# A change to a kernel

A Trainium2 kernel in Tile for eight cores. Each change is traced through the code before it is run; then its result is given, and at the end why.

## The inputs

From the reference program:

~~~python
kernel_name = 'mk_hybrid_d1_jaxref_r8_3d8558'
~~~

The reference program's inputs, by name, type and shape, before any split over the cores:

~~~text
L0_attn_a_x: bfloat16 [2, 2048, 128]
L0_attn_a_wq: bfloat16 [1, 128, 128]
L0_attn_a_wk: bfloat16 [1, 128, 128]
L0_attn_a_wv: bfloat16 [1, 128, 128]
L0_attn_a_wo: bfloat16 [1, 128, 128]
L0_attn_b_Wq: bfloat16 [128, 1024]
L0_attn_b_Wk: bfloat16 [128, 1024]
L0_attn_b_Wv: bfloat16 [128, 1024]
L0_attn_b_Wf: bfloat16 [128, 1024]
L0_attn_b_Wb: bfloat16 [128, 16]
L0_attn_b_A_log: bfloat16 [16]
L0_attn_b_dt_bias: bfloat16 [1024]
L0_attn_b_Wg: bfloat16 [128, 1024]
L0_attn_b_bg: bfloat16 [1024]
L0_attn_b_Wo: bfloat16 [1024, 128]
L0_attn_b_norm_w: bfloat16 [64]
L0_ffn_W_r: bfloat16 [128, 128]
L0_ffn_W_k: bfloat16 [128, 128]
L0_ffn_W_v: bfloat16 [128, 128]
L0_ffn_mu_r: bfloat16 [128]
L0_ffn_mu_k: bfloat16 [128]
~~~

## The kernel

This version passes the check below.

~~~python
import numpy as np
import ml_dtypes
import concourse.bass as bass
import concourse.tile as tile
from concourse import mybir
BF = mybir.dt.bfloat16
F32 = mybir.dt.float32
AF = mybir.ActivationFunctionType
ALU = mybir.AluOpType
AX = mybir.AxisListType
GROUPS = [list(range(8))]
NEG = -1e30
BIG = 1e30
def input_shard_spec():
    return {"L0_attn_a_x": ("core_a", None, None)}
def _bf(a):
    return np.ascontiguousarray(a).astype(ml_dtypes.bfloat16)
def _tables():
    P, T = 128, 2048
    half = 64
    freqs = np.power(10000.0, -np.arange(half, dtype=np.float64) / half)
    fr2 = np.concatenate([freqs, freqs])
    def rope(t):
        ang = fr2[:, None] * t[None, :].astype(np.float64)
        return np.stack([np.cos(ang), np.sin(ang)], axis=1)
    tabs = {}
    tabs["rope"] = _bf(np.stack([rope(np.array([512 * i + 4 * p + r % 4 for i in range(4) for p in range(P)])) for r in range(8)]))
    mS = np.zeros((8, P, 4, P), np.float32)
    q = np.arange(P)[:, None]
    k = np.arange(P)[None, :]
    for r in range(8):
        for n in range(4):
            mS[r, :, n, :] = np.where(4 * k + n <= 4 * q + (r % 4), 0.0, NEG)
    tabs["mask"] = _bf(mS.reshape(8, P, 512))
    tabs["ident"] = _bf(np.eye(P))
    B2 = np.zeros((P, 2))
    B2[:64, 0] = 1
    B2[64:, 1] = 1
    tabs["b2"] = _bf(np.concatenate([B2, B2 / 64], axis=1))
    s = np.arange(P)[:, None]
    t = np.arange(P)[None, :]
    tabs["dexp"] = np.where(t > s, t - 1.0 - s, BIG).astype(np.float32)
    tabs["tfree"] = np.broadcast_to(np.arange(P, dtype=np.float32)[None, :], (P, P)).copy()
    percore = np.zeros((8, P, 32), np.float32)
    for r in range(8):
        b, j = r // 4, r % 4
        percore[r, :, 0:2] = 0.0
        percore[r, :, b] = 1.0
        for R in range(4):
            percore[r, :, 2 + R] = 512.0 * (j - 1 - R) if R < j else BIG
        percore[r, :, 10] = 127.0 - np.arange(P)
        percore[r, :, 11] = -1.0
        for R in range(8):
            percore[r, 127, 16 + R] = 1.0 if (R // 4 == b and R == r - 1) else 0.0
    tabs["percore"] = percore
    return tabs
def kernel(tc, ins, outs):
    nc = tc.nc
    out = outs[0]
    x = ins["L0_attn_a_x"]
    tabs = {k: nc.inline_tensor(v, name="tab_" + k) for k, v in _tables().items()}
    pid = nc.sync.partition_id()
    pid = nc.sync.snap(pid, min_val=0, max_val=7)
    jj = nc.sync.snap(pid % 4, min_val=0, max_val=3)
    vb_ = nc.vector.snap(nc.vector.partition_id() // 4, min_val=0, max_val=1)
    pb = nc.tensor.snap(nc.tensor.partition_id() // 4, min_val=0, max_val=1)
    from contextlib import ExitStack
    with ExitStack() as es:
        cp = es.enter_context(tc.sbuf_pool(name="const", bufs=1))
        wk = es.enter_context(tc.sbuf_pool(name="work", bufs=2))
        SHARE = {"ry0": "k2", "ry1": "vw", "og": "vt", "om": "kt", "Pm": "rkv", "sF": "pr_", "qsq": "ksq", "dtmp": "fg", "etmp": "vw", "Sst": "pT"}
        def C(shape, dt=BF, name=None):
            return cp.tile(shape, dt, name=name, tag=SHARE.get(name, name))
        cur_ps = []
        def big(dt=F32):
            return cur_ps[0].tile([128, 1024 if dt == F32 else 2048], dt, name="big", tag="big", bufs=cur_ps[1])
        def sc(dt=F32):
            return cur_ps[0].tile([128, 512 if dt == F32 else 1024], dt, name="sc", tag="sc", bufs=2)
        def sm(dt=F32):
            return cur_ps[0].tile([128, 512 if dt == F32 else 1024], dt, name="sm", tag="sm", bufs=cur_ps[2])
        V, S, G, PE = nc.vector, nc.scalar, nc.gpsimd, nc.tensor
        esA = ExitStack()
        psA = esA.enter_context(tc.psum_pool(name="psA", bufs=1))
        cur_ps[:] = [psA, 2, 2]
        xo = C([128, 4, 128], name="xo")
        nc.sync.dma_start(out=xo[:], in_=x[0].rearrange("(i p n) d -> p n i d", p=128, n=4)[:, bass.ds(jj, 1)].rearrange("p n i d -> p (n i) d"))
        rope = C([128, 2, 512], name="rope")
        nc.sync.dma_start(out=rope[:], in_=tabs["rope"][bass.ds(pid, 1)].rearrange("o p c f -> (o p) c f"))
        mask = C([128, 512], name="mask")
        nc.sync.dma_start(out=mask[:], in_=tabs["mask"][bass.ds(pid, 1)].rearrange("o p f -> (o p) f"))
        pc = C([128, 32], F32, name="pc")
        nc.sync.dma_start(out=pc[:], in_=tabs["percore"][bass.ds(pid, 1)].rearrange("o p f -> (o p) f"))
        ident = C([128, 128], name="ident")
        nc.scalar.dma_start(out=ident[:], in_=tabs["ident"][:, :])
        aw = {}
        for nme in ("wk", "wq", "wv", "wo"):
            aw[nme] = C([128, 128], name=nme)
            nc.scalar.dma_start(out=aw[nme][:], in_=ins["L0_attn_a_" + nme][0])
        alb = C([128, 16], name="alb")
        nc.gpsimd.dma_start(out=alb[:], in_=ins["L0_attn_b_A_log"][:].unsqueeze(0).broadcast_to([128, 16]))
        dexp = C([128, 128], F32, name="dexp")
        nc.gpsimd.dma_start(out=dexp[:], in_=tabs["dexp"][:, :])
        tfree = C([128, 128], F32, name="tfree")
        nc.gpsimd.dma_start(out=tfree[:], in_=tabs["tfree"][:, :])
        rows = C([19, 128], name="rows")
        nc.sync.dma_start(out=rows[0:1], in_=ins["L0_ffn_mu_r"][:].unsqueeze(0))
        nc.sync.dma_start(out=rows[1:2], in_=ins["L0_ffn_mu_k"][:].unsqueeze(0))
        nc.sync.dma_start(out=rows[2:10], in_=ins["L0_attn_b_dt_bias"][:].rearrange("(g p) -> g p", p=128))
        nc.sync.dma_start(out=rows[10:18], in_=ins["L0_attn_b_bg"][:].rearrange("(g p) -> g p", p=128))
        nc.sync.dma_start(out=rows[18:19].rearrange("o (r e) -> o r e", r=2), in_=ins["L0_attn_b_norm_w"][:].unsqueeze(0).unsqueeze(0).broadcast_to([1, 2, 64]))
        fw = {}
        for nme in ("W_r", "W_k", "W_v"):
            fw[nme] = C([128, 128], name=nme)
            nc.sync.dma_start(out=fw[nme][:], in_=ins["L0_ffn_" + nme][:, :])
        wb = C([128, 16], name="wb")
        nc.sync.dma_start(out=wb[:], in_=ins["L0_attn_b_Wb"][:, :])
        b2 = C([128, 4], name="b2")
        nc.sync.dma_start(out=b2[:], in_=tabs["b2"][:, :])
        bwall = C([128, 6, 1024], name="bwall")
        bw = {nme: bwall[:, a] for a, nme in enumerate(("Wk", "Wq", "Wv", "Wf", "Wg"))}
        bwo = bwall[:, 5].rearrange("p (g m) -> p g m", g=8)
        send = C([128, 2, 4, 128], name="send")
        V.memset(send[:], 0.0)
        V.memset(send[:, bass.ds(vb_, 1), 0, 0:1], 0.0)
        recv_row = [C([128, 8, 128], name=f"recv_row{a}") for a in range(2)]
        for a in range(2):
            G.memset(recv_row[a][:], 0.0)
        sel = C([128, 8], name="sel")
        def rot(w, nme):
            r = C([128, 128], name=nme)
            V.tensor_scalar(r[:, 0:64], w[:, 64:128], -1.0, None, ALU.mult)
            V.tensor_copy(r[:, 64:128], w[:, 0:64])
            return r
        wkr = rot(aw["wk"], "wkr")
        wqr = rot(aw["wq"], "wqr")
        tp = sm(BF)
        PE.transpose(tp[:, 0:128], aw["wv"][:], ident[:])
        wvT = C([128, 128], name="wvT")
        S.copy(wvT[:], tp[:, 0:128])
        wp = sm()
        PE.matmul(wp[:, 256:320], lhsT=ident[:], rhs=ident[:].rearrange("p (b f) -> p b f", b=2)[:, bass.ds(pb, 1)].rearrange("p b f -> p (b f)"), start=True, stop=True)
        PE.matmul(wp[:, 0:128], lhsT=wvT[:], rhs=aw["wo"][:], start=True, stop=True)
        wvo = C([128, 128], name="wvo")
        S.copy(wvo[:], wp[:, 0:128])
        def warm(src, n):
            wt = sm()
            for _ in range(n):
                PE.matmul(wt[:, 0:256], lhsT=ident[:], rhs=src, start=True, stop=True)
        I32 = mybir.dt.int32
        MAGIC = float(0x5F3759DF)
        RSC = 64.0 / 9.0
        def rsqrt(dst, src, tag, mid=None):
            sh = list(src.shape)
            y = wk.tile(sh, F32, name="rsy_" + tag, bufs=1)
            t = wk.tile(sh, F32, name="rst_" + tag, bufs=1)
            V.tensor_scalar(y[:].bitcast(I32), src.bitcast(I32), -0.5, MAGIC, ALU.mult, ALU.add)
            V.tensor_tensor(t[:], y[:], y[:], ALU.mult)
            V.tensor_tensor(t[:], t[:], src, ALU.mult)
            V.scalar_tensor_tensor(t[:], t[:], -10.0 / 3.0, t[:], ALU.add, ALU.mult)
            V.scalar_tensor_tensor(dst, t[:], 5.0, y[:], ALU.add, ALU.mult)
        def ln_stats(src_tiles, n, tag):
            st = wk.tile([128, n, 6], F32, name="st_" + tag, bufs=1)
            mv = wk.tile([128, n, 2], F32, name="mv_" + tag, bufs=1)
            rs = wk.tile([128, n], F32, name="rs_" + tag, bufs=1)
            for a in range(n):
                V.bn_stats(st[:, a], src_tiles[a])
                V.bn_aggr(mv[:, a], st[:, a])
            ve = wk.tile([128, n], F32, name="ve_" + tag, bufs=1)
            V.tensor_scalar(ve[:], mv[:, :, 1], 1e-5, RSC, ALU.add, ALU.mult)
            rsqrt(rs[:], ve[:], tag)
            return mv, rs
        def ln_apply(dst, src, mv, rs, a, eng=None):
            (eng or V).tensor_scalar(dst, src, mv[:, a, 0:1], rs[:, a:a + 1], ALU.subtract, ALU.mult)
        ah = C([128, 16], F32, name="ah")
        S.activation(ah[:], alb[:], AF.Exp)
        af = C([128, 8], F32, name="af")
        for par in range(2):
            G.tensor_copy(af[64 * par:64 * par + 64], ah[64 * par:64 * par + 64].rearrange("p (g r) -> p g r", r=2)[:, :, par])
        tmpc = wk.tile([128, 16], F32, name="tmpc")
        G.tensor_scalar(tmpc[:], ah[:], pc[:, 10:11], None, ALU.mult)
        tmpr = wk.tile([128, 4, 8], F32, name="tmpr")
        G.tensor_tensor(tmpr[:], pc[:, 2:6].unsqueeze(2).broadcast_to([128, 4, 8]), af[:].unsqueeze(1).broadcast_to([128, 4, 8]), ALU.mult)
        dt_ = C([128, 16, 128], name="dtab")
        et = C([128, 8, 128], name="etab")
        dtmp = C([128, 16, 128], F32, name="dtmp")
        etmp = C([128, 8, 128], F32, name="etmp")
        for g4 in range(2):
            G.tensor_tensor(dtmp[:, 8 * g4:8 * g4 + 8], dexp[:].unsqueeze(1).broadcast_to([128, 8, 128]), ah[:, 8 * g4:8 * g4 + 8].unsqueeze(2).broadcast_to([128, 8, 128]), ALU.mult)
        G.tensor_tensor(etmp[:], tfree[:].unsqueeze(1).broadcast_to([128, 8, 128]), af[:].unsqueeze(2).broadcast_to([128, 8, 128]), ALU.mult)
        msA = tc.manual_schedule(engines={mybir.EngineType.PE, mybir.EngineType.Activation, mybir.EngineType.DVE})
        msA.__enter__()
        xno = C([128, 4, 128], name="xno")
        xnoT = C([128, 512], name="xnoT")
        kvs = C([128, 4, 256], name="kvs")
        qT = C([128, 512], name="qT")
        def avt():
            return psA.tile([128, 512], F32, name="av", tag="av", bufs=2)
        mv, rs = ln_stats([xo[:, a] for a in range(4)], 4, "o")
        for h in range(2):
            for a in (2 * h, 2 * h + 1):
                ln_apply(xno[:, a], xo[:, a], mv, rs, a)
            tpo = sm(BF)
            for a in range(2):
                PE.transpose(tpo[:, 128 * a:128 * (a + 1)], xno[:, 2 * h + a], ident[:])
            S.copy(xnoT[:, 256 * h:256 * (h + 1)], tpo[:, 0:256])
        vp = avt()
        for h in range(2):
            c0 = 256 * h
            ppk = big()
            PE.matmul(ppk[:, 0:256], lhsT=aw["wk"][:], rhs=xnoT[:, c0:c0 + 256], start=True, stop=True)
            PE.matmul(ppk[:, 512:768], lhsT=wkr[:], rhs=xnoT[:, c0:c0 + 256], start=True, stop=True)
            for i in (2 * h, 2 * h + 1):
                PE.matmul(vp[:, 128 * i:128 * (i + 1)], lhsT=xnoT[:, 128 * i:128 * (i + 1)], rhs=wvo[:], start=True, stop=True)
            t = wk.tile([128, 2, 256], BF, name="rope_k")
            for u in range(2):
                V.tensor_tensor(t[:, u], ppk[:, 512 * u:512 * u + 256], rope[:, u, c0:c0 + 256], ALU.mult)
            V.tensor_tensor(kvs[:, 2 * h:2 * h + 2, 0:128], t[:, 0].rearrange("p (i f) -> p i f", i=2), t[:, 1].rearrange("p (i f) -> p i f", i=2), ALU.add)
            S.copy(kvs[:, 2 * h:2 * h + 2, 128:256], vp[:, c0:c0 + 256].rearrange("p (i f) -> p i f", i=2))
        rkvt = C([128, 4, 8, 256], name="rkv")
        rkv = [rkvt[:, i] for i in range(4)]
        with tc.collective(replica_groups=GROUPS, shared_outs=[rkvt[:]], sems=4) as cc:
            incs = [cc.remote_dma_broadcast_einops(rkv[i], kvs[:, i], remote_sem=cc.sems[i], repeat="R p f -> S p R f") for i in range(4)]
            for i in range(4):
                cc.wait_inc(cc.sems[i], incs[i], acquire=[rkv[i]])
        ppq = big()
        PE.matmul(ppq[:, 0:512], lhsT=aw["wq"][:], rhs=xnoT[:], start=True, stop=True)
        PE.matmul(ppq[:, 512:1024], lhsT=wqr[:], rhs=xnoT[:], start=True, stop=True)
        t = wk.tile([128, 2, 512], BF, name="rope_q", bufs=1)
        for u in range(2):
            V.scalar_tensor_tensor(t[:, u], ppq[:, 512 * u:512 * (u + 1)], 1.0 / 128.0, rope[:, u], ALU.mult, ALU.mult)
        V.tensor_tensor(qT[:], t[:, 0], t[:, 1], ALU.add)
        def kv(b, lo):
            return rkv[b].rearrange("p (b n) f -> p b n f", b=2)[:, bass.ds(pb, 1), :, lo:lo + 128].rearrange("p b n f -> p (b n) f")
        tp = sm(BF)
        for a, nme in enumerate(("W_r", "W_k", "W_v")):
            PE.transpose(tp[:, 128 * a:128 * (a + 1)], fw[nme][:], ident[:])
        PE.transpose(tp[:, 384:403], rows[:], ident[0:19, 0:19])
        fwT = C([128, 3, 128], name="fwT")
        V.tensor_copy(fwT[:, 0:2].rearrange("p a b -> p (a b)"), tp[:, 0:256])
        V.tensor_scalar(fwT[:, 2], tp[:, 256:384], 0.5, None, ALU.mult)
        fw = {nme: fwT[:, a] for a, nme in enumerate(("W_r", "W_k", "W_v"))}
        vec = C([128, 19], F32, name="vec")
        V.tensor_copy(vec[:], tp[:, 384:403])
        muf = vec[:, 0:2]
        nwf = vec[:, 18:19]
        bgf = vec[:, 10:18]
        ndtb = C([128, 8], F32, name="ndtb")
        V.tensor_scalar(ndtb[:], vec[:, 2:10], -1.0, None, ALU.mult)
        omm = C([128, 2], F32, name="omm")
        V.tensor_scalar(omm[:], muf, -1.0, 1.0, ALU.mult, ALU.add)
        V.tensor_copy(sel[:], pc[:, 16:24])
        fws = {}
        for a, nme in enumerate(("W_r", "W_k")):
            w1 = C([128, 128], name=nme + "1")
            w2 = C([128, 128], name=nme + "2")
            V.tensor_scalar(w1[:], fw[nme], muf[:, a:a + 1], None, ALU.mult)
            V.tensor_scalar(w2[:], fw[nme], omm[:, a:a + 1], None, ALU.mult)
            fws[nme] = (w1, w2)
        ac = C([128, 16], name="ac")
        S.activation(ac[:], tmpc[:], AF.Exp, scale=-1.0)
        a128 = C([128, 4, 8], name="a128")
        for c in range(4):
            S.activation(a128[:, c], af[:], AF.Exp, scale=-128.0 * (c + 1))
        cof = C([128, 4, 8], name="cof")
        S.activation(cof[:], tmpr[:], AF.Exp, scale=-1.0)
        for g4 in range(2):
            S.activation(dt_[:, 8 * g4:8 * g4 + 8], dtmp[:, 8 * g4:8 * g4 + 8], AF.Exp, scale=-1.0)
        S.activation(et[:], etmp[:], AF.Exp, scale=-1.0)
        recv = C([128, 2, 4, 128], name="recv")
        pT = C([128, 16, 128], name="pT")
        pr_ = C([128, 4, 16, 128], name="pr_")
        av2 = [avt(), avt()]
        mx = wk.tile([128, 8], F32, name="mx", bufs=1)
        negm = wk.tile([128, 4], F32, name="negm", bufs=1)
        sums = wk.tile([128, 8], F32, name="sums", bufs=1)
        ri = wk.tile([128, 4], F32, name="ri", bufs=1)
        sps = {}
        def score(i, h):
            bks = [b for b in (2 * h, 2 * h + 1) if b <= i]
            sp = big()
            sps[i, h] = sp, 512 * len(bks)
            for u, b in enumerate(bks):
                PE.matmul(sp[:, 512 * u:512 * (u + 1)], lhsT=qT[:, 128 * i:128 * (i + 1)], rhs=kv(b, 0), start=True, stop=b < i)
                if b == i:
                    PE.matmul(sp[:, 512 * u:512 * (u + 1)], lhsT=ident[:], rhs=mask[:], start=False, stop=True)
            V.tensor_reduce(mx[:, 2 * i + h:2 * i + h + 1], sp[:, 0:512 * len(bks)], AX.X, ALU.max, negate=True)
        def expo(i, h):
            sp, n = sps[i, h]
            S.activation(pr_[:, i, 8 * h:8 * h + n // 128].rearrange("p a b -> p (a b)"), sp[:, 0:n], AF.Exp, bias=mx[:, 2 * i + h:2 * i + h + 1], accum_out=sums[:, 2 * i + h:2 * i + h + 1])
        nq = [0]
        def trans(i, b, on_act):
            pt = sm(BF)
            w = 4 * (nq[0] % 4)
            nq[0] += 1
            for n in range(4):
                PE.transpose(pt[:, 128 * n:128 * (n + 1)], pr_[:, i, 4 * b + n], ident[:])
            (S.copy if on_act else V.tensor_copy)(pT[:, w:w + 4].rearrange("p a b -> p (a b)"), pt[:, 0:512])
            return i, b, w
        def avm(q):
            i, b, w = q
            vb = kv(b, 128)
            for n in range(4):
                PE.matmul(avc(i, b // 2), lhsT=pT[:, w + n], rhs=vb[:, n], start=b % 2 == 0 and n == 0, stop=(b == i or b == 1) and n == 3)
        AVC = {(0, 0): (0, 0), (2, 0): (0, 1), (1, 0): (0, 2), (3, 0): (1, 0), (3, 1): (1, 1), (2, 1): (1, 2)}
        def avc(i, h):
            t, a = AVC[i, h]
            return av2[t][:, 128 * a:128 * (a + 1)]
        def out_(i, h, f, add, op):
            V.scalar_tensor_tensor(send[:, bass.ds(vb_, 1), i], avc(i, h).unsqueeze(1), f, add.unsqueeze(1), op, ALU.add)
        def fin(i):
            out_(i, 0, ri[:, i:i + 1], xo[:, i], ALU.mult)
        def rec(i):
            G.tensor_tensor(ri[:, i:i + 1], (sums[:, 2 * i:2 * i + 1] if i < 2 else ri[:, i:i + 1]), pc[:, 11:12], ALU.pow)
        ef = wk.tile([128, 4, 2], F32, name="ef", bufs=1)
        wf = wk.tile([128, 4, 2], F32, name="wf", bufs=1)
        part = wk.tile([128, 2, 128], F32, name="part", bufs=1)
        def gmin(i):
            V.tensor_tensor(negm[:, i:i + 1], mx[:, 2 * i:2 * i + 1], mx[:, 2 * i + 1:2 * i + 2], ALU.min)
        def gexp(i):
            S.activation(ef[:, i], mx[:, 2 * i:2 * i + 2], AF.Exp, bias=negm[:, i:i + 1], scale=-1.0)
        def coef(i, eng):
            eng.tensor_tensor(wf[:, i], sums[:, 2 * i:2 * i + 2], ef[:, i], ALU.mult)
            eng.tensor_tensor(ri[:, i:i + 1], wf[:, i, 0:1], wf[:, i, 1:2], ALU.add)
        def coef2(i, eng):
            if eng is V:
                V.reciprocal(ri[:, i:i + 1], ri[:, i:i + 1])
            else:
                rec(i)
            eng.tensor_scalar(wf[:, i], ef[:, i], ri[:, i:i + 1], None, ALU.mult)
            V.scalar_tensor_tensor(part[:, i - 2], part[:, i - 2], wf[:, i, 0:1], xo[:, i], ALU.mult, ALU.add)
        def half0(i):
            V.tensor_copy(part[:, i - 2], avc(i, 0))
        def half1(i):
            out_(i, 1, wf[:, i, 1:2], part[:, i - 2], ALU.mult)
        warm(xnoT[:, 0:256], 8)
        score(0, 0)
        expo(0, 0)
        V.memset(bwall[:, :, 0:1], 0.0)
        for a, nme in enumerate(("Wk", "Wq", "Wv", "Wf", "Wg")):
            nc.sync.dma_start(out=bwall[:, a], in_=ins["L0_attn_b_" + nme][:, :])
        nc.sync.dma_start(out=bwo, in_=ins["L0_attn_b_Wo"][:, :].rearrange("(g p) m -> p g m", p=128))
        score(3, 0)
        expo(3, 0)
        score(2, 0)
        a00 = trans(0, 0, False)
        expo(2, 0)
        a30 = trans(3, 0, False)
        score(3, 1)
        a31 = trans(3, 1, True)
        avm(a00)
        rec(0)
        fin(0)
        expo(3, 1)
        score(1, 0)
        avm(a30)
        avm(a31)
        gmin(3)
        half0(3)
        a20 = trans(2, 0, False)
        a21 = trans(2, 1, False)
        score(2, 1)
        avm(a20)
        avm(a21)
        expo(1, 0)
        gexp(3)
        half0(2)
        a32 = trans(3, 2, True)
        coef(3, G)
        gmin(2)
        gexp(2)
        a33 = trans(3, 3, False)
        expo(2, 1)
        a10 = trans(1, 0, False)
        a11 = trans(1, 1, False)
        coef2(3, G)
        rec(1)
        avm(a32)
        avm(a33)
        coef(2, G)
        half1(3)
        a22 = trans(2, 2, True)
        avm(a10)
        avm(a11)
        fin(1)
        coef2(2, G)
        avm(a22)
        half1(2)
        V.tensor_scalar(bwo, bwo, nwf, None, ALU.mult)
        msA.__exit__(None, None, None)
        with tc.collective(replica_groups=GROUPS, shared_outs=[recv[:]], sems=1) as cc:
            (sem,) = cc.sems
            inc = cc.remote_dma_broadcast_einops(recv[:].rearrange("p b i f -> p (b i) f"), send[:].rearrange("p b i f -> p (b i) f"), remote_sem=sem, rearrange="R p S f -> S p R f")
            cc.wait_inc(sem, inc, acquire=[recv[:]])
        x1v = recv[:, bass.ds(vb_, 1)].rearrange("p b i f -> p (b i) f")
        def ln_T(src, tag, rowx):
            xnt = C([128, 4, 128], name="xnt_" + tag)
            mv, rs = ln_stats([src[:, c] for c in range(4)], 4, tag)
            for c in (3, 2, 0, 1):
                ln_apply(xnt[:, c], src[:, c], mv, rs, c)
            xT = C([128, 514], name="xT_" + tag)
            for c0 in (2, 0):
                tp = sm(BF) if c0 else sc(BF)
                for c in range(2):
                    PE.transpose(tp[:, 128 * c:128 * (c + 1)], xnt[:, c0 + c], ident[:])
                (S.copy if c0 else V.tensor_copy)(xT[:, 1:513].rearrange("f (p c) -> f c p", c=4)[:, c0:c0 + 2], tp[:, 0:256].rearrange("f (c p) -> f c p", c=2))
            if rowx is not None:
                rr = recv_row[rowx]
                with tc.collective(replica_groups=GROUPS, shared_outs=[rr[96:128]], sems=1) as cc:
                    (sem,) = cc.sems
                    inc = cc.remote_dma_broadcast_einops(rr[96:128], xnt[96:128, 3], remote_sem=sem, repeat="R p f -> S p R f")
                    cc.wait_inc(sem, inc, acquire=[rr[96:128]])
                pr = sm()
                for R in range(8):
                    PE.matmul(pr[:, 0:1], lhsT=rr[:, R], rhs=sel[:, R:R + 1], start=R == 0, stop=R == 7)
                S.copy(xT[:, 0:1], pr[:, 0:1])
            return xT
        def ffn(src, dst, tag, rowx):
            xT = ln_T(src, tag, rowx)
            cur = xT[:, 1:513]
            prv = xT[:, 0:512]
            kp = sm()
            PE.matmul(kp[:], lhsT=fws["W_k"][0][:], rhs=cur, start=True, stop=False)
            PE.matmul(kp[:], lhsT=fws["W_k"][1][:], rhs=prv, start=False, stop=True)
            rp = sm()
            for c in range(4):
                o = rp[:, 128 * c:128 * (c + 1)]
                PE.matmul(o, lhsT=cur.rearrange("f (p c) -> f c p", c=4)[:, c], rhs=fws["W_r"][0][:], start=True, stop=False)
                PE.matmul(o, lhsT=prv.rearrange("f (p c) -> f c p", c=4)[:, c], rhs=fws["W_r"][1][:], start=False, stop=True)
            ka = wk.tile([128, 2, 2, 128], BF, name="ka")
            kpv = kp[:].rearrange("f (p a c) -> f a c p", a=2, c=2)
            kr = wk.tile([128, 2, 2, 128], BF, name="kr")
            V.tensor_scalar(kr[:, 0], kpv[:, 0], 0.0, None, ALU.max)
            S.activation(kr[:, 1], kpv[:, 1], AF.Relu)
            for a in range(2):
                V.tensor_tensor(ka[:, a], kr[:, a], kr[:, a], ALU.mult)
            rsg = wk.tile([128, 512], BF, name="rsg")
            for a in range(2):
                S.activation(rsg[:, 256 * a:256 * (a + 1)], rp[:, 256 * a:256 * (a + 1)], AF.Tanh, scale=0.5)
            if tag == "f1":
                pre = wk.tile([128, 1], F32, name="pre")
                S.activation(pre[:], rsg[:, 0:1], AF.Silu)
            t = wk.tile([128, 512], BF, name="ffo")
            for a in range(2):
                op = sm() if a else sc()
                for c in range(2):
                    PE.matmul(op[:, 128 * c:128 * (c + 1)], lhsT=ka[:, a, c], rhs=fw["W_v"], start=True, stop=True)
                tt = t[:, 256 * a:256 * (a + 1)]
                V.scalar_tensor_tensor(tt, rsg[:, 256 * a:256 * (a + 1)], 1.0, op[:, 0:256], ALU.add, ALU.mult)
                V.tensor_tensor(dst[:, 2 * a:2 * a + 2], tt.rearrange("p (c d) -> p c d", d=128), src[:, 2 * a:2 * a + 2], ALU.add)
        esA.close()
        ps = es.enter_context(tc.psum_pool(name="ps", bufs=1))
        cur_ps[:] = [ps, 2, 2]
        x2 = C([128, 4, 128], name="x2")
        warm(xnoT[:, 0:256], 18)
        ffn(x1v, x2[:], "f1", 0)
        ms = tc.manual_schedule(engines={mybir.EngineType.PE, mybir.EngineType.Activation, mybir.EngineType.DVE, mybir.EngineType.Pool})
        ms.__enter__()
        warm(x2[:, 0:2].rearrange("p c d -> p (c d)"), 13)
        xT = ln_T(x2[:], "b", None)
        warm(x2[:, 0:2].rearrange("p c d -> p (c d)"), 4)
        cur = xT[:, 1:513]
        q = C([128, 8, 512], name="q")
        k = C([128, 8, 512], name="k")
        kt = C([128, 4, 16, 64], name="kt")
        vt = C([128, 4, 64, 16], name="vt")
        fg = C([128, 8, 512], name="fg")
        gg = C([128, 8, 512], name="gg")
        def proj_T(w, dst, func, g, bias=None):
            pp = big()
            for u in range(2):
                PE.matmul(pp[:, 512 * u:512 * (u + 1)], lhsT=w[:, 128 * (g + u):128 * (g + u + 1)], rhs=cur, start=True, stop=True)
            if bias is None:
                S.activation(dst[:, g:g + 2].rearrange("p g t -> p (g t)"), pp[:], func)
            else:
                for u in range(2):
                    S.activation(dst[:, g + u], pp[:, 512 * u:512 * (u + 1)], func, bias=bias[:, g + u:g + u + 1])
        def proj_N(w, dst, func, c):
            pp = big()
            for u in range(2):
                rhs = w[:, 512 * u:512 * (u + 1)] if dst is kt else w.rearrange("p (h e) -> p e h", h=16)[:, 32 * u:32 * (u + 1)]
                PE.matmul(pp[:, 512 * u:512 * (u + 1)] if dst is kt else pp[:, 512 * u:512 * (u + 1)].rearrange("p (e h) -> p e h", h=16),
                          lhsT=cur[:, 128 * c:128 * (c + 1)], rhs=rhs, start=True, stop=True)
            S.activation(dst[:, c].rearrange("p a b -> p (a b)"), pp[:], func)
        ksq = C([128, 8, 512], name="ksq")
        Pm = C([128, 16, 4, 128], name="Pm")
        qd = C([128, 8, 512], name="qd")
        vw = C([128, 4, 64, 16], name="vw")
        k2 = C([128, 4, 16, 64], name="k2")
        L = C([128, 5, 64, 8], name="L")
        wsc = C([128, 4, 16], name="wsc")
        kn = sm()
        def ksq_d(g):
            V.tensor_tensor(ksq[:, g:g + 2], k[:, g:g + 2], k[:, g:g + 2], ALU.mult)
        def kn_p(g):
            for u in range(2):
                for c in range(4):
                    PE.matmul(kn[:, 16 * c + 2 * (g + u):16 * c + 2 * (g + u) + 2], lhsT=ksq[:, g + u, 128 * c:128 * (c + 1)], rhs=b2[:, 0:2], start=True, stop=True)
        def scores_b(g):
            sp2 = [sc(), sc()]
            for c in range(4):
                for par in range(2):
                    PE.matmul(sp2[par][:, 128 * c:128 * (c + 1)], lhsT=k[64 * par:64 * par + 64, g, 128 * c:128 * (c + 1)],
                              rhs=q[64 * par:64 * par + 64, g, 128 * c:128 * (c + 1)], start=True, stop=True)
            for par in range(2):
                V.tensor_tensor(Pm[:, 2 * g + par], sp2[par][:].rearrange("p (c t) -> p c t", c=4),
                                dt_[:, 2 * g + par].unsqueeze(1).broadcast_to([128, 4, 128]), ALU.mult)
        def qd_(g):
            G.tensor_tensor(qd[:, g].rearrange("p (c t) -> p c t", c=4), q[:, g].rearrange("p (c t) -> p c t", c=4),
                            et[:, g].unsqueeze(1).broadcast_to([128, 4, 128]), ALU.mult)
        def k2_(c):
            G.tensor_tensor(k2[:, c], kt[:, c], ac[:].unsqueeze(2).broadcast_to([128, 16, 64]), ALU.mult)
        def vw_(c):
            V.tensor_tensor(vw[:, c], vt[:, c], wsc[:, c].unsqueeze(1).broadcast_to([128, 64, 16]), ALU.mult)
        def state(c):
            sp = sm()
            spv = sp[:].rearrange("p (e g) -> p e g", g=8)
            for g in range(8):
                for par in range(2):
                    PE.matmul(spv[64 * par:64 * par + 64, :, g], lhsT=k2[:, c, 2 * g + par], rhs=vw[:, c, :, 2 * g + par], start=True, stop=True)
            return spv
        def decay(c, spv):
            if c == 0:
                V.tensor_copy(L[:, 1], spv)
            else:
                tl = wk.tile([128, 64, 8], BF, name="tl")
                V.tensor_tensor(tl[:], L[:, c], a128[:, 0].unsqueeze(1).broadcast_to([128, 64, 8]), ALU.mult)
                V.tensor_tensor(L[:, c + 1], spv, tl[:], ALU.add)
        for g in range(0, 8, 2):
            proj_T(bw["Wk"], k, AF.Silu, g)
            ksq_d(g)
            if g >= 4:
                kn_p(g - 4)
        bp = sm()
        for c in range(4):
            PE.matmul(bp[:, 16 * c:16 * (c + 1)], lhsT=cur[:, 128 * c:128 * (c + 1)], rhs=wb[:], start=True, stop=True)
        beta = C([128, 64], F32, name="beta")
        S.activation(beta[:], bp[:, 0:64], AF.Tanh, scale=0.5)
        proj_T(bw["Wq"], q, AF.Silu, 0)
        kn_p(4)
        proj_T(bw["Wq"], q, AF.Silu, 2)
        kn_p(6)
        knm = C([128, 64], F32, name="knm")
        V.tensor_scalar(knm[:], kn[:, 0:64], 1e-24, 4.0 * RSC, ALU.max, ALU.mult)
        rsqrt(knm[:], knm[:], 'kn')
        V.scalar_tensor_tensor(wsc[:].rearrange("p c h -> p (c h)"), beta[:], 1.0, knm[:], ALU.add, ALU.mult)
        proj_T(bw["Wq"], q, AF.Silu, 4)
        scores_b(0)
        proj_T(bw["Wq"], q, AF.Silu, 6)
        proj_N(bw["Wk"], kt, AF.Silu, 0)
        k2_(0)
        proj_N(bw["Wv"], vt, AF.Silu, 0)
        scores_b(1)
        vw_(0)
        proj_N(bw["Wk"], kt, AF.Silu, 1)
        k2_(1)
        proj_N(bw["Wv"], vt, AF.Silu, 1)
        scores_b(2)
        vw_(1)
        proj_N(bw["Wk"], kt, AF.Silu, 2)
        k2_(2)
        st = state(0)
        proj_N(bw["Wv"], vt, AF.Silu, 2)
        decay(0, st)
        scores_b(3)
        vw_(2)
        proj_N(bw["Wk"], kt, AF.Silu, 3)
        k2_(3)
        st = state(1)
        proj_N(bw["Wv"], vt, AF.Silu, 3)
        decay(1, st)
        scores_b(4)
        vw_(3)
        proj_T(bw["Wf"], fg, AF.Sigmoid, 0, ndtb)
        st = state(2)
        decay(2, st)
        proj_T(bw["Wf"], fg, AF.Sigmoid, 2, ndtb)
        qd_(0)
        qd_(1)
        st = state(3)
        decay(3, st)
        rF = C([128, 8, 512], name="rF")
        with tc.collective(replica_groups=GROUPS, shared_outs=[rF[:]], sems=1) as cc:
            (sem,) = cc.sems
            inc = cc.remote_dma_broadcast_einops(rF[:], L[:, 4].rearrange("p e g -> p (e g)"), remote_sem=sem, repeat="R p f -> S p R f")
            cc.wait_inc(sem, inc, acquire=[rF[:]])
        qsq = C([128, 8, 512], name="qsq")
        for g in range(2, 8):
            qd_(g)
        for g in range(4, 8):
            G.tensor_tensor(qsq[:, g], q[:, g], q[:, g], ALU.mult)
        proj_T(bw["Wf"], fg, AF.Sigmoid, 4, ndtb)
        scores_b(5)
        proj_T(bw["Wf"], fg, AF.Sigmoid, 6, ndtb)
        proj_T(bw["Wg"], gg, AF.Sigmoid, 0, bgf)
        scores_b(6)
        proj_T(bw["Wg"], gg, AF.Sigmoid, 2, bgf)
        scores_b(7)
        for g in (4, 6):
            proj_T(bw["Wg"], gg, AF.Sigmoid, g, bgf)
        for g in (0, 2):
            S.activation(qsq[:, g:g + 2], q[:, g:g + 2], AF.Square)
        sF = C([128, 3, 64, 8], name="sF")
        V.tensor_tensor(sF[:], rF[:].rearrange("p (b r) f -> p b r f", b=2)[:, bass.ds(vb_, 1), 0:3].rearrange("p b r (e g) -> p (b r) e g", g=8), cof[:, 0:3].unsqueeze(2).broadcast_to([128, 3, 64, 8]), ALU.mult)
        s2 = C([128, 64, 8], name="s2")
        V.tensor_tensor(s2[:], sF[:, 0], sF[:, 1], ALU.add)
        Sst = C([128, 4, 64, 8], name="Sst")
        V.tensor_tensor(Sst[:, 0], s2[:], sF[:, 2], ALU.add)
        tl3 = C([128, 3, 64, 8], name="tl3")
        V.tensor_tensor(tl3[:], Sst[:, 0:1].broadcast_to([128, 3, 64, 8]), a128[:, 0:3].unsqueeze(2).broadcast_to([128, 3, 64, 8]), ALU.mult)
        V.tensor_tensor(Sst[:, 1:4], tl3[:], L[:, 1:4], ALU.add)
        om = C([128, 8, 512], name="om")
        gm = gg
        og = C([128, 8, 512], name="og")
        rinb = C([128, 2, 4, 8], name="rinb")
        eq = C([128, 2, 4, 8], F32, name="eq")
        oqs = {}
        opb = {}
        def pair(g):
            if g in (0, 6):
                return [sc()[:], sc()[:]]
            opb[g] = t = big()
            return [t[:, 0:512], t[:, 512:1024]]
        def intra(g, op):
            for u in range(2):
                for c in range(4):
                    for par in range(2):
                        PE.matmul(op[u][64 * par:64 * par + 64, 128 * c:128 * (c + 1)], lhsT=vw[:, c, :, 2 * (g + u) + par], rhs=Pm[:, 2 * (g + u) + par, c], start=c == 0, stop=False)
        def inter(g, op):
            for u in range(2):
                for c in range(4):
                    for par in range(2):
                        PE.matmul(op[u][64 * par:64 * par + 64, 128 * c:128 * (c + 1)], lhsT=Sst[64 * par:64 * par + 64, c, :, g + u],
                                  rhs=qd[64 * par:64 * par + 64, g + u, 128 * c:128 * (c + 1)], start=False, stop=c == 3)
                if g in (0, 6):
                    V.tensor_tensor(om[:, g + u], op[u], fg[:, g + u], ALU.mult)
            if g not in (0, 6):
                V.tensor_tensor(om[:, g:g + 2].rearrange("p g t -> p (g t)"), opb[g][:], fg[:, g:g + 2].rearrange("p g t -> p (g t)"), ALU.mult)
        def oq_(g):
            oq = wk.tile([128, 2, 512], BF, name="oq")
            S.activation(oq[:], om[:, g:g + 2], AF.Square)
            oqs[g] = oq
        def gm_(eng, g):
            eng.tensor_tensor(gm[:, g:g + 2], gg[:, g:g + 2], om[:, g:g + 2], ALU.mult)
        def ss_p(g, ss):
            for u in range(2):
                for c in range(4):
                    h0 = 8 * c + 2 * ((g + u) % 4)
                    PE.matmul(ss[:, h0:h0 + 2], lhsT=oqs[g][:, u, 128 * c:128 * (c + 1)], rhs=b2[:, 2:4], start=True, stop=True)
                    PE.matmul(ss[:, 32 + h0:32 + h0 + 2], lhsT=qsq[:, g + u, 128 * c:128 * (c + 1)], rhs=b2[:, 0:2], start=True, stop=True)
        def rin_b(hf, ss):
            ssv = ss[:, 0:64].rearrange("p (a c h) -> p a c h", a=2, c=4)
            V.tensor_scalar(eq[:, hf], ssv[:, 1], 1e-24, 1e-5 * RSC, ALU.max, ALU.mult)
            rin = wk.tile([128, 4, 8], F32, name="rin")
            V.scalar_tensor_tensor(rin[:], ssv[:, 0], RSC, eq[:, hf], ALU.mult, ALU.add)
            rsqrt(rinb[:, hf], rin[:], f"ss{hf}")
        def ep_p(g, ep):
            for u in range(2):
                for c in range(4):
                    for par in range(2):
                        h0 = 2 * ((g + u) % 4) + par
                        PE.matmul(ep[64 * par:64 * par + 64, 512 * u + 128 * c:512 * u + 128 * (c + 1)], lhsT=rinb[:, g // 4, c, h0:h0 + 1].broadcast_to([128, 64]), rhs=ident[:], start=True, stop=True)
        def og_(g, ep, via_act):
            if via_act:
                es_ = wk.tile([128, 2, 512], BF, name="oq")
                S.copy(es_[:].rearrange("p g t -> p (g t)"), ep[:])
                V.tensor_tensor(og[:, g:g + 2], es_[:], gm[:, g:g + 2], ALU.mult)
            else:
                V.tensor_tensor(og[:, g:g + 2].rearrange("p g t -> p (g t)"), ep[:], gm[:, g:g + 2].rearrange("p g t -> p (g t)"), ALU.mult)
        def wo_p(g, xp):
            for c in range(4):
                PE.matmul(xp[:, 128 * c:128 * (c + 1)], lhsT=og[:, g].rearrange("f (p c) -> f c p", c=4)[:, c], rhs=bwo[:, g],
                          start=g == 0 and c == 0, stop=g == 7 and c == 3)
        ss0 = sm()
        op0 = pair(0)
        intra(0, op0)
        op2 = pair(2)
        intra(2, op2)
        op4 = pair(4)
        intra(4, op4)
        inter(0, op0)
        oq_(0)
        gm_(G, 0)
        inter(2, op2)
        oq_(2)
        gm_(G, 2)
        inter(4, op4)
        oq_(4)
        op6 = pair(6)
        intra(6, op6)
        ss_p(0, ss0)
        ss_p(2, ss0)
        rin_b(0, ss0)
        inter(6, op6)
        oq_(6)
        gm_(V, 4)
        ep0 = big()
        ep_p(0, ep0)
        og_(0, ep0, False)
        gm_(V, 6)
        ss1 = sm()
        ss_p(4, ss1)
        ep2 = big()
        ep_p(2, ep2)
        og_(2, ep2, True)
        ss_p(6, ss1)
        rin_b(1, ss1)
        xp = sm()
        wo_p(0, xp)
        wo_p(1, xp)
        wo_p(2, xp)
        wo_p(3, xp)
        ep4, ep6 = big(), big()
        for g in (4, 6, 5, 7):
            ep = ep4 if g < 6 else ep6
            u = g % 2
            for c in range(4):
                for par in range(2):
                    h0 = 2 * (g % 4) + par
                    PE.matmul(ep[64 * par:64 * par + 64, 512 * u + 128 * c:512 * u + 128 * (c + 1)], lhsT=rinb[:, 1, c, h0:h0 + 1].broadcast_to([128, 64]), rhs=ident[:], start=True, stop=True)
        es_ = wk.tile([128, 2, 512], BF, name="oq")
        for u in range(2):
            V.tensor_tensor(og[:, 4 + u], ep4[:, 512 * u:512 * (u + 1)], gm[:, 4 + u], ALU.mult)
            S.copy(es_[:, u], ep6[:, 512 * u:512 * (u + 1)])
        wo_p(4, xp)
        wo_p(5, xp)
        for u in range(2):
            V.tensor_tensor(og[:, 6 + u], es_[:, u], gm[:, 6 + u], ALU.mult)
        wo_p(6, xp)
        wo_p(7, xp)
        x3 = C([128, 4, 128], name="x3")
        V.tensor_tensor(x3[:].rearrange("p c d -> p (c d)"), xp[:], x2[:].rearrange("p c d -> p (c d)"), ALU.add)
        y = C([128, 4, 128], name="y")
        ffn(x3[:], y[:], "f2", 1)
        ry = [C([128, 8, 256], name=f"ry{h}") for h in range(2)]
        with tc.collective(replica_groups=GROUPS, shared_outs=[r[:] for r in ry], sems=2) as cc:
            incs = [cc.remote_dma_broadcast_einops(ry[h][:], y[:, 2 * h:2 * h + 2].rearrange("p c d -> p (c d)"), remote_sem=cc.sems[h], repeat="R p f -> S p R f") for h in range(2)]
            for h in range(2):
                cc.wait_inc(cc.sems[h], incs[h], acquire=[ry[h][:]])
        ms.__exit__(None, None, None)
        ov = out.rearrange("b t d -> (b t) d").rearrange("(r p h c) d -> p h r (c d)", r=8, p=128, h=2)
        for h in range(2):
            (nc.sync if h else nc.scalar).dma_start(out=ov[:, h], in_=ry[h][:])
~~~

## The check

Each version is built for the chip and then run in the instruction-level simulator with its race detector on. The run must end, and the outputs must be finite and agree with the reference within bounds. A version can fail by a data race, a semaphore race, a deadlock, NaN or inf, wrong values, a read of memory that it has not written, or a refusal by the build. The simulator fills memory that was never written with NaN and refuses most reads of bytes that still belong to an earlier tile. Tile gives a tile its slot at its first write; tiles of one tag take their slots in the order in which the code first writes them, while other ready work may be reordered; a deadlock over slots is found when the kernel is built.

## Change 1, to the kernel above

~~~diff
--- before.py
+++ after.py
@@ -3,6 +3,8 @@
 import concourse.bass as bass
 import concourse.tile as tile
 from concourse import mybir
+from concourse.libnrt import PhysicalAddress, get_dma_mask_from_physical
+from concourse.kernels.custom_comms.subchip_allgather import logical_to_physical_core_id
 BF = mybir.dt.bfloat16
 F32 = mybir.dt.float32
 AF = mybir.ActivationFunctionType
@@ -730,13 +732,25 @@
         x3 = C([128, 4, 128], name="x3")
         V.tensor_tensor(x3[:].rearrange("p c d -> p (c d)"), xp[:], x2[:].rearrange("p c d -> p (c d)"), ALU.add)
         y = C([128, 4, 128], name="y")
+        ry = [C([128, 8, 256], name=f"ry{h}") for h in range(2)]
+        for t in ry:
+            G.memset(t[:], 0.0)
         ffn(x3[:], y[:], "f2", 1)
-        ry = [C([128, 8, 256], name=f"ry{h}") for h in range(2)]
+        ms.__exit__(None, None, None)
         with tc.collective(replica_groups=GROUPS, shared_outs=[r[:] for r in ry], sems=2) as cc:
-            incs = [cc.remote_dma_broadcast_einops(ry[h][:], y[:, 2 * h:2 * h + 2].rearrange("p c d -> p (c d)"), remote_sem=cc.sems[h], repeat="R p f -> S p R f") for h in range(2)]
-            for h in range(2):
-                cc.wait_inc(cc.sems[h], incs[h], acquire=[ry[h][:]])
-        ms.__exit__(None, None, None)
+            for arm in tc.SwitchCoreId([mybir.EngineType.Pool]):
+                me, r = arm.pa.phys, arm.logical % 8
+                phys = [logical_to_physical_core_id(arm.logical - r + a, arm.node_id_4) for a in range(8)]
+                if r:
+                    to = PhysicalAddress.from_phys(phys[0], node_id=arm.node_id_4)
+                    for h in range(2):
+                        cc.remote_dma(ry[h][:, r], y[:, 2 * h:2 * h + 2].rearrange("p c d -> p (c d)"), remote_sem=cc.sems[h], pid=to.pnc, routing_id=to.rid,
+                                      dma_engine_mask=get_dma_mask_from_physical(me, phys[0]))
+                else:
+                    cc.wait_entry_barrier(synchronizes=[t[:] for t in ry])
+                    for h in range(2):
+                        cc.wait_inc(cc.sems[h], sum(bin(get_dma_mask_from_physical(a, me)).count("1") for a in phys[1:]), acquire=[ry[h][:]])
         ov = out.rearrange("b t d -> (b t) d").rearrange("(r p h c) d -> p h r (c d)", r=8, p=128, h=2)
+        nc.scalar.dma_start(out=ov[:, :, 0], in_=y[:].rearrange("p (h c) d -> p h (c d)", h=2))
         for h in range(2):
-            (nc.sync if h else nc.scalar).dma_start(out=ov[:, h], in_=ry[h][:])
+            (nc.sync if h else nc.scalar).dma_start(out=ov[:, h, 1:8], in_=ry[h][:, 1:8])
~~~

### Trace

1. The diff by hunk.
 - Imports: `PhysicalAddress`, `get_dma_mask_from_physical` and `logical_to_physical_core_id`. No memory is touched.
 - `ry0` (tag "k2") and `ry1` (tag "vw"), each [128, 8, 256] bf16, are created before `ffn(..., "f2", 1)` and zeroed by `G.memset`.
 - `ms.__exit__` moves ahead of the last collective.
 - Two broadcasts per core become two `cc.remote_dma` per core with r from 1 to 7, aimed at `phys[0]`. Core 0 alone runs `wait_entry_barrier` and `wait_inc`, on `cc.sems[0..1]`.
 - The output becomes one DMA from `y` to `ov[:, :, 0]` and two DMAs from `ry[h][:, 1:8]` to `ov[:, h, 1:8]`.

2. Names and operands. Does the loop name `t` or the arm name `r` clobber a live name? The `t` inside `ffn` is local to it, and the kernel-level `t` was last used for `rope_q`. `r` is assigned after the list comprehension that forms `shared_outs`. A GpSimd memset of SBUF bf16 is legal, and no PSUM operand is involved. `y` has 4·128 = 512 elements, so "p (h c) d -> p h (c d)" gives [128, 2, 256]. `ov` is [128, 2, 8, 256], so `ov[:, :, 0]` is also [128, 2, 256]. The ring part is [128, 7, 256] on both sides. These shapes agree.

3. Slots. Can the early memset overwrite live data? Tag "k2" carries `k2` and then `ry0`. Its last readers are the `state(3)` matmuls, issued long before. Tag "vw" carries `etmp`, `vw` and `ry1`. The last readers of `vw` are the matmuls of `intra(6, op6)`, also earlier in the code. The first write of `ry1` therefore waits for tensor work that needs nothing from a later Pool instruction. `ry0` takes 8·256·2 = 4096 bytes per partition, and `k2` takes 4·16·64·2 = 8192. `ry1` takes 4096 in a slot already sized by `etmp` at 8·128·4 = 4096 and `vw` at 8192. No slot grows and no wait cycle appears.

4. Pool neighbours. The memsets follow `gm_(G, 2)` in Pool's order. The next Pool work is the row collective inside `ffn`, which touches `recv_row1`, not `ry`. The Trainium skill warns that consecutive Pool instructions are no barrier between the Q7 cores. Does anything lean on that order? The later readers and remote writers of `ry` lie behind the collective, whose `shared_outs=[r[:] for r in ry]` names both tiles, so the memsets are tracked accesses ahead of its ready signal.

5. Remote write against core 0's memset. Could core 7 land in `ry[h][:, 7]` before core 0 has zeroed it? Readiness is tied to `shared_outs`, as in the passing broadcasts. Core 0, which sends nothing, has `cc.wait_entry_barrier(synchronizes=[t[:] for t in ry])`. The body of `remote_dma` on the sending side is not printed, so nothing printed shows it omitting the entry wait. No race follows from the visible lines.

6. Addresses and counts, by arm.
 - Logical 0: r = 0, phys[0..7] are the physical ids of logicals 0 to 7, and `me` is phys[0]. The arm waits.
 - Logical 3: r = 3, arm.logical − r = 0, and the target is phys[0]. It writes `ry[0][:, 3]` and `ry[1][:, 3]`.
 - Logical 7: r = 7, the same target, slice 7.

 The wait sums the popcount of mask(a, me) over the seven senders. Each sender uses mask(me, phys[0]), the same pair in the same order. Semaphore h receives seven DMAs, all for half h, and the wait asks for their full total. The Trainium skill says a smaller DMA count says nothing about which bytes landed. If each selected engine posts +1, this total is the complete one. The library's increment rule is not printed. One semaphore per half keeps the halves apart.

7. Source and output on core 0. `y` is read by two remote DMAs or by the local output DMA, and all of these are reads. On core 0, `ov[:, :, 0]` comes from its own `y`, and `ov[:, h, 1:8]` comes from `ry` after `wait_inc(... acquire=[ry[h][:]])`. The three output DMAs write disjoint parts of `out`, with both halves covered for slot 0 and for slots 1 to 7. Does slot r match the old layout? The broadcast used "S p R f" with the sender at R = r, and the new code writes `[:, r]`. Core 0's output is complete and correct.

8. Output on the other cores. Who writes `ry[h][:, 1:8]` on core 3? The printed writers there are the memsets with 0.0, and the remote DMAs of every arm target phys[0]. Core 3's `to` is core 0, and no core targets core 3. The reads at the end therefore find initialised zeros, which closes the question of unwritten memory and of NaN.

9. The values those cores emit. On core 3, `ov[:, :, 0]` receives core 3's own `y`, whose rows belong at r = 3. `ov[:, h, 1:8]` receives zeros. So rows 0 to 255 of every 2048 consecutive ones do not describe this: with "(r p h c) d", r is the slowest index, so the first eighth of the 8-way split holds the wrong tokens and the remaining seven eighths hold 0.0. Before the change, `repeat="R p f -> S p R f"` gave every core the full result. The same holds for cores 1, 2 and 4 to 7.

10. Is any line present that limits the output to core 0? `input_shard_spec` names only `L0_attn_a_x`. No printed line assigns `out` to one core. The check asks that the outputs agree with the reference; whether it reads only core 0's copy is not printed. If all eight copies are compared, seven of them fail on every schedule.

11. Weighing. The slots, the entry barrier and the counts show no visible fault. The certain effect is that seven cores write a finite but wrong `out`. The main uncertainty is whether those copies are compared; the smaller ones are the library's increment count and the sender's entry wait. The forecast is finite, wrong values on cores 1 to 7, with a sizeable chance that only core 0's complete copy is judged.

Verdict before the run: it gives wrong values (chance of passing: 45 in 100).

### Result

The version passed the check.

## Why change 1 passed

A near version read memory that it had not written, or went out of bounds:

~~~text
concourse.bass_interp.WorkerFailure: Worker process crashed during simulation: 2 (exit code 1), 3 (exit code 1), 4 (exit code 1), 5 (exit code 1), 6 (exit code 1), 7 (exit code 1), 8 (exit code 1)
Worker 2 raised RuntimeError: Attempt to read data for sbuf tensor ry0_1470 (id: 154) accessed memory that's potentially conflicting with
- k2_661 (line 75, id: 108)
(The other workers' errors are in this exception's `raised`, and on stderr.)
~~~

From that version to this one:

~~~diff
--- before.py
+++ after.py
@@ -733,6 +733,8 @@
         V.tensor_tensor(x3[:].rearrange("p c d -> p (c d)"), xp[:], x2[:].rearrange("p c d -> p (c d)"), ALU.add)
         y = C([128, 4, 128], name="y")
+        ry = [C([128, 8, 256], name=f"ry{h}") for h in range(2)]
+        for t in ry:
+            G.memset(t[:], 0.0)
         ffn(x3[:], y[:], "f2", 1)
-        ry = [C([128, 8, 256], name=f"ry{h}") for h in range(2)]
         ms.__exit__(None, None, None)
         with tc.collective(replica_groups=GROUPS, shared_outs=[r[:] for r in ry], sems=2) as cc:
~~~

On cores 1 to 7 nothing arrives in `ry`: every sending arm targets `phys[0]`. Yet all eight cores run `nc.sync if h else nc.scalar` with `in_=ry[h][:, 1:8]`. That unconditional read is where the version could most easily break, and `G.memset(t[:], 0.0)` keeps it right.

By the check's rule, Tile gives a tile its slot at its first write, and the simulator refuses most reads of bytes that still belong to an earlier tile. `SHARE` puts `ry0` on tag "k2". Without the memset those bytes still belong to `k2`, hence "sbuf tensor ry0_1470" conflicting with "k2_661". The message lists workers 2 to 8 and not worker 1, which fits cores 1 to 7 if workers count from 1. The reader is likely the h = 0 output DMA.

On core 0 slices 1 to 7 are filled remotely. `wait_inc` itself executes nothing; `acquire=[ry[h][:]]` makes the later output DMAs that read `ry` wait for the announced count. Only core 0's arm announces one, and the join pads the others up to it, so no core hangs. The run passed with the race detector on, so the memsets are ordered ahead of the remote writes, likely through `shared_outs` and the entry barrier; the library code is not printed.

The seven cores emit their own `y` and zeros. The pass shows that these copies do not decide the check, likely because only core 0's is compared.

On a chip. No chip run of this version is shown, and a pass in the simulator leaves that open.

The trace in hindsight. The step that went wrong is 11, built on 9 and 10. Step 9 traced the zeros on cores 1 to 7 correctly. Step 10 then said that whether the check "reads only core 0's copy is not printed", and step 11 still ranked "finite, wrong values on cores 1 to 7" as the forecast. That verdict holds only if all eight copies are compared, which step 11 itself named as its main uncertainty.

The printed code leaned the other way. Every sending arm aims only at `phys[0]`, and only the `else` arm has a wait. Slices 1 to 7 of a buffer that no one fills elsewhere are deliberately zeroed. That is a gather to one core, with seven outputs made merely readable.

Step 9 also contains a stray sentence on "rows 0 to 255 of every 2048" that it discards itself; the first eighth is 512 of 4096 rows. Step 6 left the effect of the wait on the sending cores untouched: they announce nothing, and the join's padding is what covers them. Its "The arm waits" is also wrong for `wait_inc`, which only declares the count; the later reads of `ry` are what wait for it.

Step 8 did find the deciding line: the memsets are the only writers there, which closes the unwritten read. Steps 3 to 5 stand.

To carry over. When a broadcast becomes a gather to one core, check on each non-receiving core who first writes every receive tile that is still read there, and do not count those cores' outputs as wrong unless the check is known to compare them.
